# A change to a kernel

A Trainium2 kernel in raw Bass. Each change is traced through the code before it is run; then its result is given, and at the end why.

## The inputs

From the reference program:

~~~python
kernel_name = 'mk_seq_postln_d2_jaxref_r8_4bf7a7'
~~~

The reference program's inputs, by name, type and shape:

~~~text
L0_attn_x: float32 [4, 512, 128]
L0_attn_wq: float32 [1024, 128]
L0_attn_w_kv_down: float32 [64, 128]
L0_attn_w_k_up: float32 [1024, 64]
L0_attn_w_v_up: float32 [1024, 64]
L0_attn_wo: float32 [128, 1024]
L0_ffn_keys: float32 [16, 128]
L0_ffn_w1: float32 [16, 512, 128]
L0_ffn_b1: float32 [16, 512]
L0_ffn_w2: float32 [16, 128, 512]
L0_ffn_b2: float32 [16, 128]
L0_ffn_rw: float32 [16, 128]
L0_ffn_rb: float32 [16]
L1_attn_Wq: float32 [128, 128]
L1_attn_Wk: float32 [128, 128]
L1_attn_Wv: float32 [128, 128]
L1_ffn_wqkv: float32 [2, 128, 1536]
L1_ffn_q_scale: float32 [2, 64]
L1_ffn_k_scale: float32 [2, 64]
L1_ffn_wo: float32 [2, 512, 128]
L1_ffn_ln_g: float32 [2, 128]
L1_ffn_ln_b: float32 [2, 128]
L1_ffn_w1: float32 [2, 128, 682]
L1_ffn_b1: float32 [2, 682]
L1_ffn_w2: float32 [2, 341, 128]
L1_ffn_b2: float32 [2, 128]
~~~

## The kernel

This version passes the check below. Parts that the changes do not touch are left out, as marked.

~~~python
from collections import namedtuple
from contextlib import ExitStack
import numpy as np
import concourse.bass as bass
from concourse import mybir
ALU = mybir.AluOpType
ACT = mybir.ActivationFunctionType
AX = mybir.AxisListType
F32 = mybir.dt.float32
BF16 = mybir.dt.bfloat16
F32R = mybir.dt.float32r
I32 = mybir.dt.int32
U32 = mybir.dt.uint32
P = 128
NB = 4
S = 512
D = 128
TPB = S // P
NT = NB * TPB
EPS = 1e-5
HD0 = 64
NP0 = 8
# ... lines 23 to 25 left out
NE = 16
FF = 512
FB = FF // P
# ... lines 29 to 35 stand in the diff
NH1 = 16
HD1 = 8
QUADS = NH1 // 4
# ... lines 39 to 48 left out
class Preloaded:
    def __init__(self, nc, ctx, io):
        self.loads = []
        def tile(name, shape, dt=F32):
            return ctx.enter_context(nc.sbuf_tensor("pre_" + name, shape, dt))
# ... lines 54 to 87 left out
class HeadTiles:
    def __init__(self, nc, ctx):
        def sb(name, shape, dt=F32):
            return ctx.enter_context(nc.sbuf_tensor("a_" + name, shape, dt))
# ... lines 92 to 114 left out
def front(nc, ctx, io, keep, heads, y):
    def sb(name, shape, dt=F32):
        return ctx.enter_context(nc.sbuf_tensor("m_" + name, shape, dt, side="right"))
    def sem(name):
        return nc.alloc_semaphore("a_" + name)
    ps = keep["ps"]
# ... lines 121 to 123 left out
    x, xT, ident = keep["x"], keep["xT"], keep["ident"]
    first, head = keep["first"], keep["head"]
    identb = first.identb
    wqk, wvo, wkT, wd, wdT, wv, woT = heads.wqk, heads.wvo, heads.wkT, heads.wd, heads.wdT, heads.wv, heads.woT
    cos, sin, cmask, lat = heads.cos, heads.sin, heads.cmask, heads.lat
    qk_c, qk_s, qk_r, qkT = heads.qk_c, heads.qk_s, heads.qk_r, heads.qkT
    negmax, den, rden, rden_x = heads.negmax, heads.den, heads.rden, heads.rden_x
# ... lines 131 to 137 stand in the diff
    xr = sb("xr", [P, RING, ROW])
    yo = sb("yo", [P, RING, D])
# ... lines 140 to 142 left out
    before = sb("before", [P, P])
    upto = sb("upto", [P, NE, NE])
    tile_no = sb("tile_no", [P, 2])
    iota, region, keysT, rwT, rb = (sb(n, [P, NE]) for n in ("iota", "region", "keysT", "rwT", "rb"))
    b2 = sb("b2", [NE, D])
    stats = sb("stats", [P, 2, NT, 6])
# ... lines 149 to 156 stand in the diff
    top = sb("top", [P, TPB, 8])
    topi = sb("topi", [P, TPB, 8], U32)
    topf, tops, tope = (sb(n, [P, TPB, TOPK]) for n in ("topf", "tops", "tope"))
    topz, topr = (sb(n, [P, TPB]) for n in ("topz", "topr"))
    hit, hitw, hitp = (sb(n, [P, TPB, TOPK, NE]) for n in ("hit", "hitw", "hitp"))
    gates = sb("gates", [P, TPB, NE])
    gatesT = sb("gatesT", [NE, S])
    sel = sb("sel", [P, TPB, NE])
    seen = sb("seen", [P, TPB + 1, NE])
    pos = sb("pos", [P, TPB, NE])
    slotf = sb("slotf", [P, TPB, TOPK])
# ... lines 168 to 180 stand in the diff
    const_ld = sem("const_ld")
    lat_ld = sem("lat_ld")
# ... lines 183 to 208 left out
    y_add = sem("y_add")
    id_ld = sem("id_ld")
    fill_ld = sem("fill_ld")
    w2_ld = sem("w2_ld")
    consts = sem("consts")
# ... lines 214 to 216 left out
    stats_done = sem("stats_done")
    mv_done = sem("mv_done")
    norm_step = sem("norm_step")
    rstd_done = sem("rstd_done")
# ... lines 221 to 223 left out
    rows_done = sem("rows_done")
# ... lines 225 to 233 left out
    rank_ev = sem("rank_ev")
    slot_step = sem("slot_step")
    slot_done = sem("slot_done")
    sent = sem("sent")
# ... lines 238 to 244 stand in the diff
    b2_add = sem("b2_add")
    w1_ld = [sem(f"w1_ld{k}") for k in range(WRING)]
# ... lines 247 to 251 left out
    gelu_done = sem("gelu_done")
    down_mm = sem("down_mm")
# ... lines 254 to 260 stand in the diff
    NLATER = 3
    NROUTE = 9
    NFILL = NE + 2
    NI = NP0 * NB
    SCALE = HD0 ** -0.5
    GATE = 11
    LASTB = NB - 1
# ... lines 268 to 271 left out
        return ps[:, 1 + (NU * n + 2 * p + j) % 3, :]
    def tiles(b):
# ... lines 274 to 283 stand in the diff
    def _(sp):
        def load(dst, src, done):
            sp.dma_start(dst, src).then_inc(done, 16)
        def load_later(dst, src):
            sp.dma_start(dst, src).then_inc(o_ld, 16)
# ... lines 289 to 302 left out
        for dst, src in ((keysT, "keysT"), (rwT, "rwT"), (iota, "iota"), (region, "region"), (b2, "b2"),
                         (before, "before"), (tile_no, "tile_no")):
# ... lines 305 to 307 left out
        for dst, src in ((first.wq, "c_wqT"), (first.wk, "c_wkT"), (first.wv, "c_wvT"), (first.rot, "c_rot")):
            load(dst[:, :], io[src], head_ld)
        load(w2[:, :, :], io["w2T"], w2_ld)
        for e in range(NE):
            load(rows_d[e * NT * P:(e + 1) * NT * P, :].rearrange("(t p) c -> t (p c)", p=P),
                 io["pad"][e:e + 1, :].broadcast_to([NT, P * ROW]), fill_ld)
# ... lines 314 to 320 stand in the diff
                load(rows[:, :, :, D:D + 1], io["ids"][:, tiles(b), :, None], id_ld)
        def table_out(k):
            sp.wait_ge(tab_done, k + 1)
            sp.dma_start(tab_d[k], tab[:, k, :]).then_inc(tab_st, 16)
# ... lines 325 to 361 stand in the diff
        for k in range(RING):
            sp.wait_ge(y_sent[k], 16 * ((NTILE - 1 - k) // RING + 1))
        for b in range(NB):
            sp.dma_start(y[:, b, :, :, :], y_d[b * S * TOPK:(b + 1) * S * TOPK, :]
                         .rearrange("(t p k) d -> p t k d", p=P, k=TOPK)).then_inc(y_ld[b], 16)
        sp.wait_ge(pre_ld, 16 * len(loads))
    @block.gpsimd
    def _(pool):
# ... lines 370 to 375 left out
        def widen(n):
            pool.wait_ge(recip, n + 1)
            wait_past(pool, r_mm, n)
            nc.gpsimd.tensor_tensor(rden_x[:, :].rearrange("p (u d) -> p u d", u=NU),
                                    rden[:, :, None].broadcast_to([P, NU, LAT]),
                                    ones[:, None, 0:LAT].broadcast_to([P, NU, LAT]), ALU.mult).then_inc(r_wide, 1)
        def deviation(i, b):
            t = tiles(b)
# ... lines 384 to 396 stand in the diff
            nc.gpsimd.tensor_tensor(keys_x2[:, :], keysT[:, :], keysT[:, :], ALU.add).then_inc(route_step, 1)
            pool.wait_ge(route_step, 2)
            nc.gpsimd.tensor_tensor(router[:, :], keys_x2[:, :], rwT[:, :], ALU.add).then_inc(route_step, 1)
        def copy_rows(b, ts):
            pool.wait_ge(norm_done, b + 1)
            wait_past(pool, sent, 16 * TPB * TOPK * b)
# ... lines 403 to 451 stand in the diff
                if h == 1:
                    deviation(0, b)
                if h == 2:
# ... lines 455 to 475 stand in the diff
        act.wait_ge(set_mm, 1)
        nc.scalar.activation(wqk[:, :, P:2 * P], ps[:, 2:4, :].rearrange("p a (h n) -> p (a h) n", n=P),
                             ACT.Copy).then_inc(set_ev, 1)
        def copy_qkT(n, w):
            act.wait_ge(qkT_mm, 2 * n + w + 1)
            nc.scalar.activation(qkT[:, n % 2, w, :], qk_ps, ACT.Copy).then_inc(qkT_ev, 1)
        def exp(n, p, j):
# ... lines 483 to 486 left out
            nc.scalar.activation(prob[:, u % 4, 0:width(p)], score_ps(n, p, j)[:, 0:width(p)], ACT.Exp,
                                 bias=negmax[:, u:u + 1],
                                 accum_out=den[:, n % 2, 2 * i + j:2 * i + j + 1]).then_inc(exp_done, 1)
        def copy_pT(n, p):
            act.wait_ge(pT_mm, NU * n + 2 * p + 2)
            nc.scalar.activation(probT[:, 1, 0:width(p)], ps[:, 5, 0:width(p)], ACT.Copy).then_inc(pT_ev[1], 1)
        def copy_o(n):
            act.wait_ge(o_mm, n + 1)
            wait_past(act, o_norm, n)
            nc.scalar.activation(o_sb[:, :], o_ps, ACT.Copy).then_inc(o_ev, 1)
        def normalise(b):
# ... lines 498 to 504 stand in the diff
            nc.scalar.activation(xT[:, b, :], m_ps, ACT.Copy).then_inc(turn_ev, 1)
# ... lines 506 to 508 left out
        def copy_gates(b):
            act.wait_ge(gT_mm, b + 1)
            nc.scalar.activation(gatesT[:, :], ps[0:NE, 7, :], ACT.Copy).then_inc(gT_ev, 1)
        def gelus(j):
            act.wait_ge(up_mm, j + 1)
            wait_past(act, down_mm, j - 1)
# ... lines 515 to 523 stand in the diff
            b, h = routed(n)
# ... lines 525 to 561 left out
        for j in range(NTILE):
            if j == 1:
                normalise(LASTB)
            gelus(j)
            if j == 3:
                copy_xT(LASTB)
            if j == 6:
# ... lines 569 to 581 stand in the diff
    def _(dve):
        dve.wait_ge(q_ld, 32)
        nc.vector.tensor_scalar(wqk[:, 0, 0:P], wqk[:, 0, 0:P], SCALE, None, ALU.mult).then_inc(wq_scaled, 1)
        nc.vector.tensor_scalar(wqk[:, 1:NP0, 0:P], wqk[:, 1:NP0, 0:P], SCALE, None, ALU.mult
                                ).then_inc(wq_scaled, 1)
        dve.wait_ge(rope_ld, 32)
        def rope(n, w):
            h = HD0 // 2
            src = qk_ps.rearrange("p (t g d) -> p t g d", t=TPB, d=HD0)
# ... lines 591 to 612 left out
        def normalise(n):
# ... lines 614 to 616 left out
            nc.vector.tensor_tensor(oT[:, :], m_ps, o_sb[:, :], ALU.mult).then_inc(o_norm, 1)
        def add_y(n):
            dve.wait_ge(y_mm, n + 1)
            wait_past(dve, y_add, n)
            ts = tiles(n // NP0)
            nc.vector.tensor_tensor(x[:, ts, :], m_ps.rearrange("p (t d) -> p t d", d=D), x[:, ts, :],
                                    ALU.add).then_inc(y_add, 1)
# ... lines 624 to 633 stand in the diff
            ins.then_inc(mv_done, 1)
        def route_bias():
            dve.wait_ge(sq_mm, 1)
            nc.vector.tensor_tensor(rbias[:, :], rb[:, :], ps[:, 7, 0:NE], ALU.subtract).then_inc(bias_done, 1)
# ... lines 638 to 682 left out
        def take_ranks(b):
            dve.wait_ge(rank_mm, b + 1)
            nc.vector.tensor_tensor(pos[:, :, :], m_ps[:, 0:TPB * NE].rearrange("p (t e) -> p t e", e=NE),
                                    region[:, None, :].broadcast_to([P, TPB, NE]), ALU.add).then_inc(slot_step, 1)
            nc.vector.tensor_copy(count[:, b % 2, :], m_ps[:, TPB * NE:(TPB + 1) * NE]).then_inc(rank_ev, 1)
        def slots(b):
            dve.wait_ge(slot_step, 3 * b + 1)
            nc.vector.tensor_tensor(hitp[:, :, :, :], hit[:, :, :, :],
                                    pos[:, :, None, :].broadcast_to([P, TPB, TOPK, NE]), ALU.mult
                                    ).then_inc(slot_step, 1)
            dve.wait_ge(slot_step, 3 * b + 2)
# ... lines 694 to 755 stand in the diff
            nc.vector.tensor_tensor(x[:, tiles(b), :], m_ps.rearrange("p (t d) -> p t d", d=D), x[:, tiles(b), :],
                                    ALU.add).then_inc(b2_add, 1)
# ... lines 758 to 761 left out
        def weigh(j):
            dve.wait_ge(down_mm, j + 1)
            if j >= RING:
# ... lines 765 to 787 stand in the diff
        for n in range(NI):
# ... lines 789 to 821 left out
            if b >= 0:
                if h == 0:
                    moments(0, b)
                if h == 3:
                    tops_of(b)
                if h == 4:
# ... lines 828 to 835 stand in the diff
        normalise(NI - 1)
        add_y(NI - 1)
        copy_xg(1)
        moments(0, LASTB)
        for j in range(NTILE):
# ... lines 841 to 843 left out
            if j == 5:
                take_logits(LASTB)
                tops_of(LASTB)
            if j == 6:
                weights(LASTB)
            if j == 8:
# ... lines 850 to 880 stand in the diff
        def project(n, w):
            if w:
                pe.wait_ge(rope_mul, 2 * n + 1)
            else:
                wait_past(pe, qkT_ev, 2 * n)
            b, h = n // NP0, n % NP0
            for t in range(TPB):
                ins = nc.tensor.matmul(qk_ps[:, t * P:(t + 1) * P], xT[:, b, t * P:(t + 1) * P],
                                       wqk[:, h, w * P:(w + 1) * P], start=True, stop=True)
            ins.then_inc(qk_mm, 1)
# ... lines 891 to 972 left out
        def value_weights():
# ... lines 974 to 978 left out
                                           start=True, stop=True)
# ... lines 980 to 986 stand in the diff
            pe.wait_ge(norm_done, b + 1)
            pe.wait_ge(y_add, NP0 * (b + 1) + 1 if b < LASTB else NI)
            for t in range(TPB):
                ins = nc.tensor.transpose(m_ps[:, t * P:(t + 1) * P], x[:, b * TPB + t, :], ident[:, :])
# ... lines 991 to 1030 left out
        def up(j):
            pe.wait_ge(w1_ld[j % WRING], 16 * (j // WRING + 1))
            pe.wait_ge(xg_ev, j + 1)
            if j < 2:
                pe.wait_ge(exp_done, NU * NI)
            else:
                pe.wait_ge(gelu_done, FB * (j - 1))
            for f in range(FB):
                ins = nc.tensor.matmul(up_ps(j, f), w1[:, j % WRING, f * P:(f + 1) * P], xgT[:, j % 2, :],
# ... lines 1040 to 1049 stand in the diff
            else:
                pe.wait_ge(down_ev, j - 1)
            pe.wait_ge(gelu_done, FB * (j + 1))
            for f in range(FB):
                ins = nc.tensor.matmul(down_ps(j), hid[:, j % 2, f, :],
# ... lines 1055 to 1066 stand in the diff
        key_weights()
        pe.wait_ge(set_ev, 1)
        project(0, 1)
# ... lines 1070 to 1134 left out
        for j in range(NTILE):
# ... lines 1136 to 1144 left out
            if j == 7:
                ranks(LASTB)
            if j == 10:
                turn_gates(LASTB)
# ... lines 1149 to 1171 stand in the diff
        self.nc, self.keep, self.ps = nc, keep, keep["ps"]
        def sb(name, shape, dt=F32):
            return ctx.enter_context(nc.sbuf_tensor("c_sb_" + name, shape, dt))
        def sem(name):
            return nc.alloc_semaphore("c_" + name)
# ... lines 1177 to 1197 left out
    def project(self, pe, m, w):
        first = self.keep["first"]
        if m and w:
            pe.wait_ge(self.st_done, 3)
        self.nc.tensor.matmul(self.product(m, w), (first.wq, first.wk)[w][:, m * P:(m + 1) * P],
                              self.keep["xT"][:, 0, :], start=True, stop=True).then_inc(self.qk_mm, 1)
# ... lines 1204 to 1221 left out
    def leading(self, act, m, w):
# ... lines 1223 to 1226 left out
        self.nc.scalar.activation(self.lead[:, w, :], self.product(m, w), ACT.Copy,
                                  scale=self.keep["first"].rot[:, c:c + 1]).then_inc(self.lead_ev, 1)
# ... lines 1229 to 1231 left out
    def remain(self, dve, m, w):
        dve.wait_ge(self.lead_ev, 2 * m + w + 1)
        c = (2 * w + 1) * NB
        self.nc.vector.scalar_tensor_tensor(self.st[:, w, m, :], self.product(m, w), self.keep["first"].rot[:, c:c + 1],
                                            self.lead[:, w, :], ALU.mult, ALU.subtract).then_inc(self.st_done, 1)
    def maxima(self, dve, k):
        g = 2 * (k % 2)
        dve.wait_ge(self.max_mm, 2 * k + 2)
        self.nc.vector.tensor_reduce(self.negmax[:, 0, k // 2, g:g + 2],
                                     self.ps[:, self.bank(k, 0):self.bank(k, 0) + 2, :], AX.X, ALU.max, negate=True
                                     ).then_inc(self.max_done, 2)
# ... lines 1243 to 1249 left out
def attention1(nc, keep, tiles):
    def sb(name, shape, dt=F32):
        return tiles.tile("c_sb_" + name, shape, dt)
    def sem(name):
        return nc.alloc_semaphore("c_" + name)
    ps = keep["ps"]
# ... lines 1256 to 1258 left out
    head = keep["head"]
# ... lines 1260 to 1263 left out
    first = keep["first"]
# ... lines 1265 to 1277 left out
    x, xT, xs, ident = keep["x"], keep["xT"], keep["xT_full"], keep["ident"]
# ... lines 1279 to 1291 left out
    stats_done = sem("stats_done")
    mv_done = sem("mv_done")
    var_done = sem("var_done")
    rstd_done = sem("rstd_done")
# ... lines 1296 to 1303 left out
    AHEAD = 11
    SCALE = HD1 ** -0.5
# ... lines 1306 to 1315 left out
    def wait_bank(pe, turn, i):
        last = turn - 1
# ... lines 1318 to 1331 left out
    def gpsimd(pool, local):
# ... lines 1333 to 1353 left out
        def deviation(b):
            t = slice(b * TPB, (b + 1) * TPB)
            pool.wait_ge(mv_done, b + 1)
            nc.gpsimd.tensor_tensor(n_var[:, t], n_mv[:, t, 1], eps[:, :], ALU.add).then_inc(var_done, 1)
            pool.wait_ge(var_done, b + 1)
            nc.gpsimd.tensor_tensor(n_rstd[:, t], n_var[:, t], neg_half[:, :], ALU.pow).then_inc(rstd_done, 1)
        def save(b):
            ts = slice(b * TPB, (b + 1) * TPB)
# ... lines 1362 to 1377 left out
    def scalar(act, local):
# ... lines 1379 to 1392 left out
        def exps(e):
# ... lines 1394 to 1396 left out
            for i in range(2):
                act.wait_ge(e_mm, 2 * e + i + 1)
                nc.scalar.activation(pT[:, m % 2, g + i, t, :], ps[:, pair(exp_turn(e)).start + i, :], ACT.Exp,
                                     scale=SCALE).then_inc(exp_done, 1)
# ... lines 1401 to 1448 left out
    def vector(dve, local, tables):
        def remain(m, w):
            dve.wait_ge(lead_ev, 2 * m + w + 1)
            if m >= 4:
                dve.wait_ge(e_mm, 2 * NUNIT * (m - 3))
            c = (2 * w + 1) * NB + m // QUADS
            nc.vector.scalar_tensor_tensor(st[:, w, m % 4, :], m_ps, rot[:, c:c + 1], lead[:, w, :],
                                           ALU.mult, ALU.subtract).then_inc(st_done, 1)
        def maxima(k):
            m, t, g = split(k)
            if k % NUNIT == 0 and m >= 2:
                dve.wait_ge(sh_step, 2 * (m - 1))
            for i in range(2):
                dve.wait_ge(max_mm, 2 * k + i + 1)
                nc.vector.tensor_reduce(negmax[:, m % 2, t, g + i:g + i + 1], ps[:, pair(max_turn(k)).start + i, :],
                                        AX.X, ALU.max, negate=True).then_inc(max_done, 1)
# ... lines 1465 to 1482 left out
        def moments(b):
            dve.wait_ge(x_add, QUADS * (b + 1))
            for n in range(b * TPB, (b + 1) * TPB):
                nc.vector.bn_stats(n_stats[:, n, :], x[:, n, :]).then_inc(stats_done, 1)
            dve.wait_ge(stats_done, TPB * (b + 1))
            for n in range(b * TPB, (b + 1) * TPB):
                ins = nc.vector.bn_aggr(n_mv[:, n, :], n_stats[:, n, :])
            ins.then_inc(mv_done, 1)
# ... lines 1491 to 1552 left out
    def tensor(pe, local):
        def project(m, w):
            b, q = m // QUADS, m % QUADS
            pe.wait_ge(st_done, 2 * m + w)
            if m >= 5 and w == 0:
                pe.wait_ge(att_done, m - 4)
            nc.tensor.matmul(m_ps, (wq, wk)[w][:, q * P:(q + 1) * P], xT[:, b, :],
                             start=True, stop=True).then_inc(qk_mm, 1)
# ... lines 1561 to 1726 left out
def local_attention(nc, keep, tiles, layer):
# ... lines 1728 to 1736 left out
    def sb(name, shape):
        return tiles.tile("l_sb_" + name, shape)
    def sem(name):
        return nc.alloc_semaphore(f"l{layer}_" + name)
    ps = keep["ps"]
# ... lines 1742 to 1772 left out
    x, xs, ident = keep["x"], keep["xT_full"], keep["ident"]
    inited = sem("inited")
    tab_done = sem("tab_done")
# ... lines 1776 to 1803 left out
    y_add = sem("y_add")
    def tab(tile, t, a, b):
# ... lines 1806 to 1864 left out
    def scalar(act):
# ... lines 1866 to 1898 left out
        def exps(n, t, k):
# ... lines 1900 to 1903 left out
            for i in range(2):
                u = head(k, i)
                ins = nc.scalar.activation(prob[:, k % 2, keys(t, i)], ps[:, 2 + k % 2, keys(t, i)], ACT.Exp,
                                           bias=negmax[:, u:u + 1], scale=rn[:, t, u:u + 1], accum_out=den[:, t % 2, u:u + 1])
# ... lines 1908 to 2212 left out
    def sb(name, shape):
        return tiles.tile("g_sb_" + name, shape)
    def sem(name):
        return nc.alloc_semaphore(f"g{layer}_" + name)
    ps = keep["ps"]
# ... lines 2218 to 2220 left out
    stats = sb("stats", [P, NT, 6])
    mv = sb("mv", [P, NT, 2])
    var = sb("var", [P, NT])
    rstd = sb("rstd", [P, NT])
# ... lines 2225 to 2230 left out
    x, x3, ident = keep["x"], keep["x3"], keep["ident"]
# ... lines 2232 to 2240 left out
    stats_done = sem("stats_done")
    mv_done = sem("mv_done")
    var_done = sem("var_done")
    rstd_done = sem("rstd_done")
# ... lines 2245 to 2252 left out
    y_add = sem("y_add")
# ... lines 2254 to 2272 left out
        def deviation(b):
            t = slice(b * TPB, (b + 1) * TPB)
            pool.wait_ge(mv_done, b + 1)
            nc.gpsimd.tensor_tensor(var[:, t], mv[:, t, 1], eps[:, :], ALU.add).then_inc(var_done, 1)
            pool.wait_ge(var_done, b + 1)
            nc.gpsimd.tensor_tensor(rstd[:, t], var[:, t], neg_half[:, :], ALU.pow).then_inc(rstd_done, 1)
# ... lines 2279 to 2334 left out
        def moments(b):
            dve.wait_ge(h_mm, b + 1)
            for t in range(TPB):
                nc.vector.bn_stats(stats[:, b * TPB + t, :], ps[:, 1, t * P:(t + 1) * P]).then_inc(stats_done, 1)
            dve.wait_ge(stats_done, TPB * (b + 1))
            for t in range(TPB):
                ins = nc.vector.bn_aggr(mv[:, b * TPB + t, :], stats[:, b * TPB + t, :])
            ins.then_inc(mv_done, 1)
# ... lines 2343 to 2524 left out
    tiles = Tiles(nc, ctx)
# ... lines 2526 to 2613 left out
def program(nc, io, out):
    with ExitStack() as ctx:
        def tile(name, shape, dt=F32):
            return ctx.enter_context(nc.sbuf_tensor("keep_" + name, shape, dt))
        ps = ctx.enter_context(nc.psum_tensor("ps", [P, 8, 512], F32))
        xT_full = tile("xT", [P, NB, S + 1])
        first = First(*(tile(n, [P, QUADS * P]) for n in ("wq", "wk")), tile("wv", [P, P]), tile("rot", [P, 4 * NB]),
                      tile("identb", [P, P], BF16))
        keep = dict(ps=ps, x=tile("x", [P, NT, D]), ident=tile("ident", [P, P]),
                    xT_full=xT_full, xT=xT_full[:, :, 1:S + 1], first=first)
        with nc.cleanup_on_exit(), ExitStack() as shared:
# ... lines 2625 to 2634 left out
            keep["x3"] = shared.enter_context(nc.sbuf_tensor("keep_x3", [P, NT, D], F32))
# ... lines 2636 to 2648 left out
    c["iota"] = np.tile(np.arange(NE, dtype=f32), (P, 1))
    c["region"] = np.tile(np.arange(NE, dtype=f32) * NT * P, (P, 1))
    c["upto"] = np.tile(np.tri(NE, dtype=f32).reshape(1, NE, NE), (P, 1, 1))
# ... lines 2652 to 2661 left out
    first = np.where(np.arange(HD0) < HD0 // 2, -1, 1).astype(f32)
# ... lines 2663 to 2672 left out
    scale = (base[None, :] ** power[:, None]).astype(f32)
    scale = np.concatenate([scale, scale], 1)
# ... lines 2675 to 2727 left out
~~~

## The check

Each version is built for the chip and then run in the instruction-level simulator with its race detector on. The run must end, and the outputs must be finite and agree with the reference within bounds. A version can fail by a data race, a semaphore race, a deadlock, NaN or inf, wrong values, a read of memory that it has not written, or a refusal by the build. The simulator fills memory that was never written with NaN and refuses most reads of bytes that still belong to an earlier tile. The race detector takes semaphore waits and drains, with what follows from them, as order. Queue order serves between TensorE's matmuls and transposes, except in the row-tile case below; on another engine it does not order a compute instruction's write after an earlier compute instruction's read, whatever the distance. It also counts as data races, when nothing orders them, two engines on one PSUM bank and 32-partition quadrant, reads included; two matmuls from different row tiles of one tiling mode into one bank and quadrant; and two Pool instructions in which different Q7 cores both read or both write the same 16 partitions, the cores being counted from each operand's start partition. A wait on an engine's compute instruction covers its earlier compute instructions. Most reads of SBUF or PSUM bytes last written under another tensor's name are refused, padding included.

## Change 1, to the kernel above

~~~diff
--- before.py
+++ after.py
@@ -29,7 +29,8 @@
 TOPK = 4
 PADID = NB * S * TOPK
 NTILE = (NB * S * TOPK - NE) // P + NE
-EARLY = ((NB - 1) * S * TOPK - NE * (P - 1)) // P
+PARTS = (16, 16, NTILE - 32)
+AHEAD = 4
 ROW = D + 2
 RING = 12
 WRING = 4
@@ -131,7 +132,7 @@
     prob, probT, o_sb, oT = heads.prob, heads.probT, heads.o_sb, heads.oT
     rows_d = nc.dram_tensor("m_rows_d", ((NE * NT + NE) * P, ROW), F32).ap()
     y_d = nc.dram_tensor("m_y_d", (NB * S * TOPK + 2 * NE * P, D), F32).ap()
-    tab_d = nc.dram_tensor("m_tab_d", (2, P, 2), I32).ap()
+    tab_d = nc.dram_tensor("m_tab_d", (len(PARTS), P, 2), I32).ap()
     w2 = sb("w2", [P, NE * FB, D])
     w1 = sb("w1", [P, WRING, FF + FB])
     rows = sb("rows", [P, TPB, TOPK, ROW])
@@ -149,8 +150,8 @@
     mv = sb("mv", [P, 2, NT, 2])
     var = sb("var", [P, 2, NT])
     rstd = sb("rstd", [P, 2, NT])
-    nmean = sb("nmean", [P, NT])
-    nbias = sb("nbias", [P, NT])
+    nmean = sb("nmean", [P, 2, NT])
+    nbias = sb("nbias", [P, 2, NT])
     eps, neg_half, neg_one = (sb(n, [P, TPB]) for n in ("eps", "neg_half", "neg_one"))
     keys_x2, keys_sq, router, rbias = (sb(n, [P, NE]) for n in ("keys_x2", "keys_sq", "router", "rbias"))
     logits = sb("logits", [P, TPB, NE])
@@ -168,13 +169,13 @@
     slot = sb("slot", [P, TPB, TOPK], U32)
     count = sb("count", [P, 2, NE])
     t_int = sb("t_int", [P, 2, NE], I32)
-    t_n, t_sum, t_past, t_skip, t_left, t_done = (sb(n, [P, NE]) for n in ("t_n", "t_sum", "t_past", "t_skip", "t_left",
-                                                                           "t_done"))
+    t_n, t_sum, t_past, t_skip, t_left, t_done, t_here, t_from, t_use = (
+        sb(n, [P, NE]) for n in ("t_n", "t_sum", "t_past", "t_skip", "t_left", "t_done", "t_here", "t_from", "t_use"))
     t_mul = sb("t_mul", [P, NE, NE])
     t_e, t_x, t_a, t_i = (sb(n, [P, 1]) for n in ("t_e", "t_x", "t_a", "t_i"))
     t_out = sb("t_out", [P, 2])
-    tab = sb("tab", [P, 2, 2], I32)
-    tab_row = sb("tab_row", [1, 2, 2 * P], I32)
+    tab = sb("tab", [P, len(PARTS), 2], I32)
+    tab_row = sb("tab_row", [1, len(PARTS), 2 * P], I32)
     q_ld = sem("q_ld")
     k_ld = sem("k_ld")
     rope_ld = sem("rope_ld")
@@ -238,7 +239,7 @@
     tab_step = sem("tab_step")
     tab_done = sem("tab_done")
     tab_st = sem("tab_st")
-    tab_ld = [sem(f"tab_ld{k}") for k in range(2)]
+    tab_ld = [sem(f"tab_ld{k}") for k in range(len(PARTS))]
     gT_mm = sem("gT_mm")
     gT_ev = sem("gT_ev")
     b2_mm = sem("b2_mm")
@@ -254,7 +255,7 @@
     down_ev = sem("down_ev")
     y_ld = [sem(f"y_ld{b}") for b in range(NB)]
     sum_step = sem("sum_step")
-    sum_done = [sem(f"sum_done{b}") for b in range(NB)]
+    sum_done = sem("sum_done")
     fin_norm = sem("fin_norm")
     fin_mm = sem("fin_mm")
     fin_ev = sem("fin_ev")
@@ -274,10 +275,20 @@
         return slice(b * TPB, (b + 1) * TPB)
     def routed(n):
         return n // NP0 - 1, n % NP0
+    def first_of(k):
+        return sum(PARTS[:k])
+    def part_of(j):
+        k = max(k for k in range(len(PARTS)) if j >= first_of(k))
+        return k, j - first_of(k)
+    def table_at(j, c):
+        k, i = part_of(j)
+        return tab_row[0:1, k, 2 * i + c:2 * i + c + 1]
     def xg_ps(j):
         return ps[:, 5 * (j % 2), 0:P]
     def up_ps(j, f):
         return ps[:, 1 + j % 2, f * P:(f + 1) * P]
+    def sum_ps(b):
+        return ps[:, 5 + 2 * ((b + 1) % 2), :]
     def down_ps(j):
         return ps[:, 3 + j % 2, 0:P]
     @block.sync
@@ -314,7 +325,7 @@
         load(rows_d[NE * NT * P:(NE * NT + NE) * P, :].rearrange("(e p) c -> e (p c)", p=P), io["pad"][NE:2 * NE, :], fill_ld)
         load(y_d[0:NT * TOPK * P, :].rearrange("(t p) d -> t p d", p=P), io["zeros"].broadcast_to([NT * TOPK, P, D]),
              fill_ld)
-        for b in range(NB):
+        def ids_in(b):
             if b:
                 sp.wait_ge(sent, 16 * TPB * TOPK * b)
             with nc.allow_non_contiguous_dma(reason="one number a row"):
@@ -325,37 +336,51 @@
         def table_in(k):
             sp.wait_ge(tab_st, 16 * (k + 1))
             sp.dma_start(tab_row[0:1, k, :], tab_d[k].rearrange("(a p) c -> a (p c)", a=1)).then_inc(tab_ld[k], 16)
-        def table_at(j, c):
-            k, i = (0, j) if j < EARLY else (1, j - EARLY)
-            return tab_row[0:1, k, 2 * i + c:2 * i + c + 1]
-        def fetch(j):
+        def fetch_w1(j):
             e = sp.value_load(table_at(j, 0), min_val=0, max_val=NE - 1)
             if j >= WRING:
                 sp.wait_ge(gelu_done, FB * (j - WRING + 1))
             sp.dma_start(w1[:, j % WRING, :], io["w1T"][:, bass.ds(e, 1), :].rearrange("d a f -> d (a f)")
                          ).then_inc(w1_ld[j % WRING], 16)
+        def fetch_rows(j):
             t = sp.value_load(table_at(j, 1), min_val=0, max_val=NE * NT + NE - 1)
             if j >= RING:
                 sp.wait_ge(y_sent[j % RING], 16 * (j // RING))
             sp.dma_start(xr[:, j % RING, :], rows_d.rearrange("(t p) c -> t p c", p=P)[bass.ds(t, 1), :, :]
                          .rearrange("a p c -> (a p) c")).then_inc(xr_ld[j % RING], 16)
+        ids_in(0)
+        ids_in(1)
+        ids_in(2)
         table_out(0)
         table_in(0)
         sp.wait_ge(fill_ld, 16 * NFILL)
-        sp.wait_ge(sent, 16 * TPB * TOPK * LASTB)
         sp.wait_ge(tab_ld[0], 16)
+        for j in range(AHEAD):
+            fetch_rows(j)
+        for j in range(WRING):
+            fetch_w1(j)
+        ids_in(LASTB)
         loads = keep["pre"].loads
         for j in range(NTILE):
-            if j == EARLY - 12:
+            if j == 2:
+                sp.wait_ge(y_add, NI)
                 table_out(1)
-            if j == EARLY - 6:
+            if j == 5:
                 table_in(1)
-            if j == EARLY:
+            if j + AHEAD == first_of(1):
+                sp.wait_ge(sent, 16 * TPB * TOPK * LASTB)
+                sp.wait_ge(tab_ld[1], 16)
+            if j + AHEAD == first_of(2) - 6:
+                table_out(2)
+            if j + AHEAD == first_of(2) - 3:
+                table_in(2)
+            if j + AHEAD == first_of(2):
                 sp.wait_ge(sent, 16 * TPB * TOPK * NB)
-                sp.wait_ge(tab_ld[1], 16)
-            fetch(j)
-            if j == 4:
-                sp.wait_ge(y_add, NI)
+                sp.wait_ge(tab_ld[2], 16)
+            if j + AHEAD < NTILE:
+                fetch_rows(j + AHEAD)
+            if WRING <= j:
+                fetch_w1(j)
             if 0 <= j - 4 < len(loads):
                 dst, src = loads[j - 4]
                 sp.dma_start(dst, src).then_inc(pre_ld, 16)
@@ -384,13 +409,11 @@
             r = NB * i + b
             pool.wait_ge(mv_done, r + 1)
             nc.gpsimd.tensor_tensor(var[:, i, t], mv[:, i, t, 1], eps[:, :], ALU.add).then_inc(norm_step, 1)
-            if i == 0:
-                nc.gpsimd.tensor_tensor(nmean[:, t], mv[:, 0, t, 0], neg_one[:, :], ALU.mult).then_inc(norm_step, 1)
-            pool.wait_ge(norm_step, 2 * (b + 1) if i == 0 else 2 * NB + b + 1)
+            nc.gpsimd.tensor_tensor(nmean[:, i, t], mv[:, i, t, 0], neg_one[:, :], ALU.mult).then_inc(norm_step, 1)
+            pool.wait_ge(norm_step, 2 * (r + 1))
             nc.gpsimd.tensor_tensor(rstd[:, i, t], var[:, i, t], neg_half[:, :], ALU.pow).then_inc(rstd_done, 1)
-            if i == 0:
-                pool.wait_ge(rstd_done, 2 * b + 1)
-                nc.gpsimd.tensor_tensor(nbias[:, t], nmean[:, t], rstd[:, 0, t], ALU.mult).then_inc(rstd_done, 1)
+            pool.wait_ge(rstd_done, 2 * r + 1)
+            nc.gpsimd.tensor_tensor(nbias[:, i, t], nmean[:, i, t], rstd[:, i, t], ALU.mult).then_inc(rstd_done, 1)
         def route_weights():
             pool.wait_ge(route_ld, 16 * NROUTE)
             nc.gpsimd.tensor_tensor(keys_sq[:, :], keysT[:, :], keysT[:, :], ALU.mult).then_inc(route_step, 1)
@@ -403,49 +426,50 @@
             for t in ts:
                 nc.gpsimd.tensor_copy(rows[:, t, :, 0:D],
                                       x[:, b * TPB + t, None, :].broadcast_to([P, TOPK, D])).then_inc(rows_done, 1)
-        def send(b, ts):
-            pool.wait_ge(slot_done, b + 1)
-            pool.wait_ge(rows_done, TPB * (b + 1))
-            pool.wait_ge(id_ld, 16 * (b + 1))
-            pool.wait_ge(fill_ld, 16 * NFILL)
-            for t in ts:
-                for k in range(TOPK):
-                    nc.gpsimd.indirect_dma_start(
-                        out=rows_d, out_offset=bass.IndirectOffsetOnAxis(ap=slot[:, t, k:k + 1], axis=0),
-                        in_=rows[:, t, k, :], in_offset=None).then_inc(sent, 16)
+        def send(b, first, last):
+            if first == 0:
+                pool.wait_ge(slot_done, b + 1)
+                pool.wait_ge(rows_done, TPB * (b + 1))
+                pool.wait_ge(id_ld, 16 * (b + 1))
+                pool.wait_ge(fill_ld, 16 * NFILL)
+            for i in range(first, last):
+                t, k = i // TOPK, i % TOPK
+                nc.gpsimd.indirect_dma_start(
+                    out=rows_d, out_offset=bass.IndirectOffsetOnAxis(ap=slot[:, t, k:k + 1], axis=0),
+                    in_=rows[:, t, k, :], in_offset=None).then_inc(sent, 16)
+        def send_some(n, i):
+            b, h = n // NP0 - 1, n % NP0
+            at = 6 * (h - 6) + 2 * i
+            if h < 6:
+                b, at = b - 1, 12 + 2 * i
+            if b >= 0 and (h >= 6 or h == 0) and at < TPB * TOPK:
+                send(b, at, at + 2)
         def send_out(j):
             pool.wait_ge(down_ev, j + 1)
             nc.gpsimd.indirect_dma_start(
                 out=y_d, out_offset=bass.IndirectOffsetOnAxis(ap=xr[:, j % RING, D:D + 1].bitcast(U32), axis=0),
                 in_=yo[:, j % RING, :], in_offset=None).then_inc(y_sent[j % RING], 16)
-        def add_parts(b):
-            pool.wait_ge(y_ld[b], 16)
-            pool.wait_ge(b2_add, NB)
-            nc.gpsimd.tensor_tensor(y[:, b, :, 0:2, :], y[:, b, :, 0:2, :], y[:, b, :, 2:4, :], ALU.add
-                                    ).then_inc(sum_done[b], 1)
-            pool.wait_ge(sum_done[b], 1)
-            nc.gpsimd.tensor_tensor(y[:, b, :, 0, :], y[:, b, :, 0, :], y[:, b, :, 1, :], ALU.add
-                                    ).then_inc(sum_done[b], 1)
-            pool.wait_ge(sum_done[b], 2)
-            nc.gpsimd.tensor_tensor(x[:, tiles(b), :], x[:, tiles(b), :], y[:, b, :, 0, :], ALU.add
-                                    ).then_inc(sum_done[b], 1)
         rope_sum(0, 0)
         rope_sum(0, 1)
         nc.gpsimd.memset(eps[:, :], EPS).then_inc(consts, 1)
         nc.gpsimd.memset(neg_half[:, :], -0.5).then_inc(consts, 1)
         nc.gpsimd.memset(neg_one[:, :], -1.0).then_inc(consts, 1)
         nc.gpsimd.memset(seen[:, 0, :], 0.0).then_inc(consts, 1)
+        nc.gpsimd.memset(t_done[:, :], 0.0).then_inc(consts, 1)
         nc.gpsimd.memset(head.shp[:, :, :, :], 0.0).then_inc(head.shp_zero, 1)
         nc.gpsimd.memset(head.oneb[:, :], 1.0).then_inc(head.ones_set, 1)
-        pool.wait_ge(consts, 5)
+        pool.wait_ge(consts, 6)
         for n in range(NI):
             b, h = routed(n)
             if n + 1 < NI:
                 rope_sum(n + 1, 0)
+            send_some(n, 0)
             if n:
                 widen(n - 1)
+            send_some(n, 1)
             if n + 1 < NI:
                 rope_sum(n + 1, 1)
+            send_some(n, 2)
             if n == 2:
                 route_weights()
             if b >= 0:
@@ -455,21 +479,16 @@
                     copy_rows(b, (0, 1))
                 if h == 3:
                     copy_rows(b, (2, 3))
-                if h == 6:
-                    send(b, (0, 1))
-                if h == 7:
-                    send(b, (2, 3))
         widen(NI - 1)
         deviation(0, LASTB)
+        send(LASTB - 1, 12, TPB * TOPK)
         for j in range(NTILE):
             if j == 2:
                 copy_rows(LASTB, range(TPB))
             send_out(j)
-            if j == 8:
-                send(LASTB, range(TPB))
-        deviation(1, 0)
-        for b in range(1, NB):
-            add_parts(b)
+            if 8 <= j < 16:
+                send(LASTB, 2 * (j - 8), 2 * (j - 8) + 2)
+        for b in range(NB):
             deviation(1, b)
     @block.scalar
     def _(act):
@@ -498,7 +517,7 @@
             act.wait_ge(rstd_done, 2 * (b + 1))
             for t in range(b * TPB, (b + 1) * TPB):
                 ins = nc.scalar.activation(x[:, t, :], x[:, t, :], ACT.Identity, scale=rstd[:, 0, t:t + 1],
-                                           bias=nbias[:, t:t + 1])
+                                           bias=nbias[:, 0, t:t + 1])
             ins.then_inc(norm_done, 1)
         def copy_xT(b):
             act.wait_ge(turn_mm, b + 1)
@@ -515,9 +534,17 @@
             for f in range(FB):
                 nc.scalar.activation(hid[:, j % 2, f, :], up_ps(j, f), ACT.Gelu,
                                      bias=w1[:, j % WRING, FF + f:FF + f + 1]).then_inc(gelu_done, 1)
+        def finish_norm(b):
+            act.wait_ge(rstd_done, 2 * (NB + b + 1))
+            for t in range(TPB):
+                n = b * TPB + t
+                src = sum_ps(b)[:, t * P:(t + 1) * P] if b else x[:, n, :]
+                ins = nc.scalar.activation(x[:, n, :], src, ACT.Identity, scale=rstd[:, 1, n:n + 1],
+                                           bias=nbias[:, 1, n:n + 1])
+            ins.then_inc(fin_norm, 1)
         def copy_fin(b):
             act.wait_ge(fin_mm, b + 1)
-            nc.scalar.activation(xT[:, b, :], ps[:, 6 + b % 2, :], ACT.Copy).then_inc(fin_ev, 1)
+            nc.scalar.activation(xT[:, b, :], ps[:, 6, :], ACT.Copy).then_inc(fin_ev, 1)
         copy_qkT(0, 0)
         copy_qkT(0, 1)
         for n in range(NI):
@@ -569,13 +596,17 @@
                 exp_top(LASTB)
             if j == 11:
                 copy_gates(LASTB)
+        finish_norm(0)
         copy_fin(0)
         head.leading(act, 0, 0)
         head.leading(act, 0, 1)
         head.leading(act, 1, 0)
+        finish_norm(1)
         copy_fin(1)
         head.leading(act, 1, 1)
+        finish_norm(2)
         copy_fin(2)
+        finish_norm(3)
         copy_fin(3)
         head.copy_shift(act)
     @block.vector
@@ -624,10 +655,13 @@
         def moments(i, b):
             if i == 0:
                 dve.wait_ge(y_add, NP0 * (b + 1))
+            elif b == 0:
+                dve.wait_ge(sum_step, 3)
             else:
-                dve.wait_ge(sum_done[b], 3)
-            for t in range(b * TPB, (b + 1) * TPB):
-                nc.vector.bn_stats(stats[:, i, t, :], x[:, t, :]).then_inc(stats_done, 1)
+                dve.wait_ge(sum_done, b)
+            for t in range(TPB):
+                src = sum_ps(b)[:, t * P:(t + 1) * P] if i and b else x[:, b * TPB + t, :]
+                nc.vector.bn_stats(stats[:, i, b * TPB + t, :], src).then_inc(stats_done, 1)
             dve.wait_ge(stats_done, TPB * (NB * i + b + 1))
             for t in range(b * TPB, (b + 1) * TPB):
                 ins = nc.vector.bn_aggr(mv[:, i, t, :], stats[:, i, t, :])
@@ -694,62 +728,53 @@
             nc.vector.tensor_reduce(slotf[:, :, :], hitp[:, :, :, :], AX.X, ALU.add).then_inc(slot_step, 1)
             dve.wait_ge(slot_step, 3 * b + 3)
             nc.vector.tensor_copy(slot[:, :, :], slotf[:, :, :]).then_inc(slot_done, 1)
-        def whole(n, src, more, out):
-            nc.vector.tensor_scalar(t_int[:, 0, :], src, more, None, ALU.add).then_inc(tab_step, 1)
+        def table(k):
+            last = k == len(PARTS) - 1
+            n = 21 * k
+            dve.wait_ge(rank_ev, k + 2)
+            nc.vector.tensor_scalar(t_int[:, 0, :], count[:, (k + 1) % 2, :], float(P - 1 if last else 0), None, ALU.add
+                                    ).then_inc(tab_step, 1)
             dve.wait_ge(tab_step, n + 1)
             nc.vector.tensor_scalar(t_int[:, 1, :], t_int[:, 0, :], 7, None, ALU.arith_shift_right
                                     ).then_inc(tab_step, 1)
             dve.wait_ge(tab_step, n + 2)
-            nc.vector.tensor_copy(out, t_int[:, 1, :]).then_inc(tab_step, 1)
-        def place(n, left):
-            dve.wait_ge(tab_step, n)
-            nc.vector.tensor_tensor(t_mul[:, :, :], upto[:, :, :], left[:, None, :].broadcast_to([P, NE, NE]), ALU.mult
-                                    ).then_inc(tab_step, 1)
-            dve.wait_ge(tab_step, n + 1)
+            nc.vector.tensor_copy(t_n[:, :], t_int[:, 1, :]).then_inc(tab_step, 1)
+            dve.wait_ge(tab_step, n + 3)
+            nc.vector.tensor_tensor(t_left[:, :], t_n[:, :], t_done[:, :], ALU.subtract).then_inc(tab_step, 1)
+            dve.wait_ge(tab_step, n + 4)
+            nc.vector.tensor_tensor(t_mul[:, :, :], upto[:, :, :], t_left[:, None, :].broadcast_to([P, NE, NE]),
+                                    ALU.mult).then_inc(tab_step, 1)
+            dve.wait_ge(tab_step, n + 5)
             nc.vector.tensor_reduce(t_sum[:, :], t_mul[:, :, :], AX.X, ALU.add).then_inc(tab_step, 1)
-            dve.wait_ge(tab_step, n + 2)
+            dve.wait_ge(tab_step, n + 6)
             nc.vector.tensor_scalar(t_past[:, :], t_sum[:, :], tile_no[:, 0:1], None, ALU.is_le).then_inc(tab_step, 1)
-            dve.wait_ge(tab_step, n + 3)
+            dve.wait_ge(tab_step, n + 7)
             nc.vector.tensor_reduce(t_e[:, :], t_past[:, :], AX.X, ALU.add).then_inc(tab_step, 1)
-            nc.vector.tensor_tensor(t_skip[:, :], t_past[:, :], left, ALU.mult).then_inc(tab_step, 1)
-            dve.wait_ge(tab_step, n + 5)
+            nc.vector.tensor_tensor(t_skip[:, :], t_past[:, :], t_left[:, :], ALU.mult).then_inc(tab_step, 1)
+            dve.wait_ge(tab_step, n + 9)
             nc.vector.tensor_reduce(t_x[:, :], t_skip[:, :], AX.X, ALU.add).then_inc(tab_step, 1)
-            dve.wait_ge(tab_step, n + 6)
+            nc.vector.tensor_scalar(t_here[:, :], iota[:, :], t_e[:, 0:1], None, ALU.is_equal).then_inc(tab_step, 1)
+            dve.wait_ge(tab_step, n + 11)
             nc.vector.tensor_tensor(t_i[:, :], tile_no[:, 0:1], t_x[:, :], ALU.subtract).then_inc(tab_step, 1)
-        def early_table():
-            dve.wait_ge(rank_ev, LASTB)
-            whole(0, count[:, (LASTB - 1) % 2, :], 0.0, t_n[:, :])
-            place(3, t_n[:, :])
-            dve.wait_ge(tab_step, 10)
-            nc.vector.tensor_copy(t_out[:, 0:1], t_e[:, :]).then_inc(tab_step, 1)
+            nc.vector.tensor_tensor(t_from[:, :], t_here[:, :], t_done[:, :], ALU.mult).then_inc(tab_step, 1)
+            dve.wait_ge(tab_step, n + 13)
             nc.vector.scalar_tensor_tensor(t_out[:, 1:2], t_e[:, :], float(NT), t_i[:, :], ALU.mult, ALU.add
                                            ).then_inc(tab_step, 1)
-            nc.vector.tensor_tensor(t_left[:, :], t_n[:, :], t_sum[:, :], ALU.subtract).then_inc(tab_step, 1)
-            dve.wait_ge(tab_step, 13)
-            nc.vector.tensor_copy(tab[:, 0, :], t_out[:, :]).then_inc(tab_done, 1)
-            nc.vector.tensor_scalar(t_left[:, :], t_left[:, :], float(EARLY), 0.0, ALU.add, ALU.max
-                                    ).then_inc(tab_step, 1)
-            dve.wait_ge(tab_step, 14)
-            nc.vector.tensor_tensor(t_done[:, :], t_left[:, :], t_n[:, :], ALU.min).then_inc(tab_step, 1)
-        def late_table():
-            dve.wait_ge(rank_ev, NB)
-            whole(15, count[:, LASTB % 2, :], float(P - 1), t_n[:, :])
-            dve.wait_ge(tab_step, 18)
-            nc.vector.tensor_tensor(t_left[:, :], t_n[:, :], t_done[:, :], ALU.subtract).then_inc(tab_step, 1)
-            place(19, t_left[:, :])
-            dve.wait_ge(tab_step, 26)
-            nc.vector.tensor_scalar(t_past[:, :], iota[:, :], t_e[:, 0:1], None, ALU.is_equal).then_inc(tab_step, 1)
-            nc.vector.scalar_tensor_tensor(t_out[:, 1:2], t_e[:, :], float(NT), t_i[:, :], ALU.mult, ALU.add
-                                           ).then_inc(tab_step, 1)
+            nc.vector.tensor_reduce(t_a[:, :], t_from[:, :], AX.X, ALU.add).then_inc(tab_step, 1)
             nc.vector.tensor_scalar(t_out[:, 0:1], t_e[:, :], float(NE - 1), None, ALU.min).then_inc(tab_step, 1)
-            dve.wait_ge(tab_step, 29)
-            nc.vector.tensor_tensor(t_skip[:, :], t_past[:, :], t_done[:, :], ALU.mult).then_inc(tab_step, 1)
-            dve.wait_ge(tab_step, 30)
-            nc.vector.tensor_reduce(t_a[:, :], t_skip[:, :], AX.X, ALU.add).then_inc(tab_step, 1)
-            dve.wait_ge(tab_step, 31)
+            dve.wait_ge(tab_step, n + 16)
             nc.vector.tensor_tensor(t_out[:, 1:2], t_out[:, 1:2], t_a[:, :], ALU.add).then_inc(tab_step, 1)
-            dve.wait_ge(tab_step, 32)
-            nc.vector.tensor_copy(tab[:, 1, :], t_out[:, :]).then_inc(tab_done, 1)
+            dve.wait_ge(tab_step, n + 17)
+            nc.vector.tensor_copy(tab[:, k, :], t_out[:, :]).then_inc(tab_done, 1)
+            if not last:
+                nc.vector.tensor_tensor(t_use[:, :], t_left[:, :], t_sum[:, :], ALU.subtract).then_inc(tab_step, 1)
+                dve.wait_ge(tab_step, n + 18)
+                nc.vector.tensor_scalar(t_use[:, :], t_use[:, :], float(PARTS[k]), 0.0, ALU.add, ALU.max
+                                        ).then_inc(tab_step, 1)
+                dve.wait_ge(tab_step, n + 19)
+                nc.vector.tensor_tensor(t_use[:, :], t_use[:, :], t_left[:, :], ALU.min).then_inc(tab_step, 1)
+                dve.wait_ge(tab_step, n + 20)
+                nc.vector.tensor_tensor(t_done[:, :], t_done[:, :], t_use[:, :], ALU.add).then_inc(tab_step, 1)
         def add_b2(b):
             dve.wait_ge(b2_mm, b + 1)
             dve.wait_ge(rows_done, TPB * (b + 1))
@@ -765,23 +790,16 @@
                 dve.wait_ge(y_sent[j % RING], 16 * (j // RING))
             nc.vector.tensor_scalar(yo[:, j % RING, :], down_ps(j), xr[:, j % RING, D + 1:D + 2], None, ALU.mult
                                     ).then_inc(down_ev, 1)
-        def add_parts(b):
-            dve.wait_ge(y_ld[b], 16)
-            nc.vector.tensor_tensor(y[:, b, :, 0:2, :], y[:, b, :, 0:2, :], y[:, b, :, 2:4, :], ALU.add
-                                    ).then_inc(sum_done[b], 1)
-            dve.wait_ge(sum_done[b], 1)
-            nc.vector.tensor_tensor(y[:, b, :, 0, :], y[:, b, :, 0, :], y[:, b, :, 1, :], ALU.add
-                                    ).then_inc(sum_done[b], 1)
-            dve.wait_ge(sum_done[b], 2)
-            dve.wait_ge(b2_add, b + 1)
-            nc.vector.tensor_tensor(x[:, tiles(b), :], x[:, tiles(b), :], y[:, b, :, 0, :], ALU.add
-                                    ).then_inc(sum_done[b], 1)
-        def finish_norm(b):
-            dve.wait_ge(rstd_done, 2 * NB + b + 1)
-            for t in range(b * TPB, (b + 1) * TPB):
-                ins = nc.vector.tensor_scalar(x[:, t, :], x[:, t, :], mv[:, 1, t, 0:1], rstd[:, 1, t:t + 1],
-                                              ALU.subtract, ALU.mult)
-            ins.then_inc(fin_norm, 1)
+        def add_parts():
+            dve.wait_ge(y_ld[0], 16)
+            nc.vector.tensor_tensor(y[:, 0, :, 0:2, :], y[:, 0, :, 0:2, :], y[:, 0, :, 2:4, :], ALU.add
+                                    ).then_inc(sum_step, 1)
+            dve.wait_ge(sum_step, 1)
+            nc.vector.tensor_tensor(y[:, 0, :, 0, :], y[:, 0, :, 0, :], y[:, 0, :, 1, :], ALU.add
+                                    ).then_inc(sum_step, 1)
+            dve.wait_ge(sum_step, 2)
+            nc.vector.tensor_tensor(x[:, tiles(0), :], x[:, tiles(0), :], y[:, 0, :, 0, :], ALU.add
+                                    ).then_inc(sum_step, 1)
         rope(0, 0)
         rope(0, 1)
         dve.wait_ge(o_ld, 16 * NLATER)
@@ -828,8 +846,8 @@
                     weights(b)
                 if h == 5:
                     slots(b)
-                if h == 5 and b == LASTB - 1:
-                    early_table()
+                if h == 5 and b:
+                    table(b - 1)
         copy_pT(NI - 1, 3)
         reciprocal(NI - 1)
         copy_xg(0)
@@ -850,31 +868,25 @@
                 take_ranks(LASTB)
                 slots(LASTB)
             if j == 9:
-                late_table()
+                table(2)
             if j == 12:
                 add_b2(LASTB)
-        add_parts(0)
+        add_parts()
         moments(1, 0)
-        finish_norm(0)
+        moments(1, 1)
         dve.wait_ge(head_ld, 64)
         head.remain(dve, 0, 0)
         head.remain(dve, 0, 1)
+        head.remain(dve, 1, 0)
         head.maxima(dve, 0)
         head.maxima(dve, 1)
-        moments(1, 1)
-        head.remain(dve, 1, 0)
-        finish_norm(1)
+        moments(1, 2)
+        head.remain(dve, 1, 1)
         head.maxima(dve, 2)
         head.maxima(dve, 3)
-        moments(1, 2)
-        head.remain(dve, 1, 1)
-        finish_norm(2)
         moments(1, 3)
-        head.maxima(dve, 4)
-        head.maxima(dve, 5)
-        finish_norm(3)
-        head.maxima(dve, 6)
-        head.maxima(dve, 7)
+        for k in range(4, 8):
+            head.maxima(dve, k)
         head.shift(dve)
     @block.tensor
     def _(pe):
@@ -980,7 +992,7 @@
             ins.then_inc(set_mm, 1)
         def route_norms():
             pe.wait_ge(route_step, 3)
-            pe.wait_ge(consts, 5)
+            pe.wait_ge(consts, 6)
             pe.wait_ge(y_add, 3)
             nc.tensor.matmul(ps[:, 7, 0:NE], ones[:, :], keys_sq[:, :], start=True, stop=True).then_inc(sq_mm, 1)
         def turn(b):
@@ -1040,10 +1052,10 @@
                                        start=True, stop=True)
             ins.then_inc(up_mm, 1)
         def down(j):
-            k, i = (0, j) if j < EARLY else (1, j - EARLY)
+            k, i = part_of(j)
             if i == 0:
                 pe.wait_ge(tab_ld[k], 16)
-            e = pe.value_load(tab_row[0:1, k, 2 * i:2 * i + 1], min_val=0, max_val=NE - 1)
+            e = pe.value_load(table_at(j, 0), min_val=0, max_val=NE - 1)
             if j < 2:
                 pe.wait_ge(exp_done, NU * NI)
                 pe.wait_ge(pT_ev[0], 4 * NI)
@@ -1055,12 +1067,19 @@
                                        w2[:, bass.ds(e * FB + f, 1), :].rearrange("p a d -> p (a d)"),
                                        start=(f == 0), stop=(f == FB - 1))
             ins.then_inc(down_mm, 1)
+        def add_parts(b):
+            pe.wait_ge(y_ld[b], 16)
+            if b == 3:
+                pe.wait_ge(fin_norm, 2)
+            for k in range(TOPK):
+                nc.tensor.matmul(sum_ps(b), ident[:, :], y[:, b, :, k, :], start=(k == 0), stop=False)
+            nc.tensor.matmul(sum_ps(b), ident[:, :], x[:, tiles(b), :], start=False, stop=True).then_inc(sum_done, 1)
         def turn_fin(b):
             pe.wait_ge(fin_norm, b + 1)
-            if b >= 2:
-                pe.wait_ge(fin_ev, b - 1)
+            if b:
+                pe.wait_ge(fin_ev, b)
             for t in range(TPB):
-                ins = nc.tensor.transpose(ps[:, 6 + b % 2, t * P:(t + 1) * P], x[:, b * TPB + t, :], ident[:, :])
+                ins = nc.tensor.transpose(ps[:, 6, t * P:(t + 1) * P], x[:, b * TPB + t, :], ident[:, :])
             ins.then_inc(fin_mm, 1)
         pe.wait_ge(wq_scaled, 1)
         project(0, 0)
@@ -1149,23 +1168,26 @@
             if j == 11:
                 biases(LASTB)
         pe.wait_ge(head_ld, 64)
+        add_parts(1)
         turn_fin(0)
         pe.wait_ge(fin_ev, 1)
         head.project(pe, 0, 0)
         head.project(pe, 0, 1)
         head.project(pe, 1, 0)
+        add_parts(2)
         head.max_scores(pe, 0)
         head.max_scores(pe, 1)
         turn_fin(1)
+        head.project(pe, 1, 1)
         head.max_scores(pe, 2)
         head.max_scores(pe, 3)
-        head.project(pe, 1, 1)
-        turn_fin(2)
+        add_parts(3)
         head.max_scores(pe, 4)
         head.max_scores(pe, 5)
-        turn_fin(3)
+        turn_fin(2)
         head.max_scores(pe, 6)
         head.max_scores(pe, 7)
+        turn_fin(3)
         head.turn_shift(pe)
 class Head:
     def __init__(self, nc, ctx, keep):
~~~

### Trace

1. Hunks, in order.
   - EARLY becomes `PARTS = (16, 16, NTILE - 32)` and `AHEAD = 4`.
   - `tab_d`, `tab`, `tab_row` and `tab_ld` get three parts.
   - `nmean` and `nbias` gain a norm index; t_here, t_from and t_use are new.
   - `sum_done` becomes one semaphore.
   - New helpers: first_of, part_of and sum_ps (banks 5 and 7); table_at moves out of SP's block.
   - SP splits fetch into rows (four ahead) and w1, and moves `ids_in`.
   - Pool: deviation makes nbias for both norms, sends come in pairs, t_done gets a memset, add_parts goes.
   - ACT gains finish_norm.
   - DVE: moments reads PSUM, there is one `table(k)`, and add_parts covers batch 0 only.
   - PE: consts 6, part_of in down, add_parts by identity matmuls, and turn_fin only in bank 6.

2. Constants. NTILE = 8176 // 128 + 16 = 79, so PARTS = (16, 16, 47). Full tiles after two batches are at least (4096 - 16·127) / 128 = 16.1, so 16. After three they are at least 4112 / 128 = 32. Parts 0 and 1 therefore hold only full tiles of batches already counted.

3. `table(k)` steps with n = 21k. t_int +1 and +2, t_n +3, t_left +4, t_mul +5, t_sum +6, t_past +7, t_e +8, t_skip +9, t_x +10, t_here +11, t_i +12, t_from +13, t_out1 +14, t_a +15, t_out0 +16, the sum +17, t_use +18 to +20, t_done +21. Each wait equals the count before its reader. Is the copy from t_out into tab exposed to the next table's t_out write? It has tab_done only, but the wait for n+18 is on a later DVE instruction and covers it. t_left's last reader is +20, which is waited for.

4. Arithmetic. `t_use` = min(max(PART - tiles before, 0), left), the experts' share of the part. The tile is 16e + i + done[e]. For k = 2 an idle tile has e = 16, `t_here` matches nothing and t_a = 0. At least 64 tiles exist in all and 32 are done, so i ≤ 46 - 32 = 14 and t ≤ 270, under the limit 271. The w1 index is clipped to 15. Counts: table(0) reads count[1] with rank_ev ≥ 2, table(1) count[0] with 3, table(2) count[1] with 4. Batch parity agrees each time.

5. Who initialises t_done before table(0)? Pool's memset is followed by `pool.wait_ge(consts, 6)`, and all later widens come after that. The normalise chain reaches DVE through r_wide and the r_mm matmul well before n = 13. The fifth original consts increment is not printed; both printed waits move from 5 to 6 together.

6. Sends. n = 14 gives positions 0, 2, 4; n = 15 gives 6, 8, 10; n = 16 gives 12, 14, and 16 is rejected. Batch 2 starts at n = 30 and 31 and ends with `send(LASTB - 1, 12, TPB * TOPK)`. The last batch takes j = 8..15, two each: 16 sends. Can the wait for slot_done at n = 14, now before widen(13), lock? DVE issues slots(0) in trip 13, which by the printed tail order (normalise(NI - 1) after the loop) needs only widen(12). No cycle shows.

7. SP start. ids_in(2) waits sent ≥ 512, so batches 0 and 1 are in rows_d before fetch_rows(0..3). Then ids_in(3) waits 768. Those last sends stand behind deviation(0, 3), which needs DVE's moments(0, 3), behind copy_xg(0) and copy_xg(1). These need rows 0 and 1, and those loads are already issued. The possible deadlock is absent.

8. The old first fetch waited for 768; the new one does not. Does DVE now overwrite `slot` or `rows` while batch 2's scatter still reads them? fetch_rows(4) follows ids_in(LASTB)'s wait for 768, and xr_ld[4] lets PE turn tile 4. weights(3) at j = 6 and slots(3) at j = 8 on DVE come after tile 4's copy. Both are covered. In the main loop, copy_rows at h = 2 waits for the previous batch's sends, and the next widens carry this to DVE before h = 4 and 5.

9. SP loop. j = 2 waits y_add and writes tab_d[1], j = 5 reads it back, j = 12 waits 768 and tab_ld[1] before rows 16. j = 22 waits for table(2), made at DVE j = 9, with rows 25 and w1 21 already requested. j = 28 waits sent ≥ 1024, met by Pool j = 15, before rows 32. A ring case: at j = 8, fetch_rows(12) wants y_sent[0] ≥ 16, that is tile 0; at j = 74, rows 78 want tile 66. w1 is fetched to j - 1 by then. Reads of rows_d beside batch 3's scatter touch full tiles, so the rows are disjoint. PE waits tab_ld at j = 0, 16, 32.

10. deviation: r = 4i + b, with norm_step 2(r+1) and rstd_done 2r+1 then 2r+2. ACT's `2 * (NB + b + 1)` is the second one for i = 1.

11. PE add_parts reads x with `y_ld[b]` waited, and for b = 3 also `fin_norm`. Is b2's addition finished? y_ld follows all y_sent, which follow down_ev up to 79, and DVE's add_b2(3) at j = 12 precedes later weighs. Since a wait on an engine's compute instruction covers its earlier compute instructions, x is final. The same chain covers the b2_add wait dropped from DVE.

12. Banks. Sums: b = 1 in 5, b = 2 in 7, b = 3 in 5. xg in bank 5 is past through xg_ev. Batch 3 reuses bank 5 after `fin_norm ≥ 2`, which follows ACT's read and, through rstd_done, DVE's. As the Trainium skill's PSUM page says, collisions go by bank × quadrant; DVE and ACT reads of one sum are ordered through mv_done and rstd_done. The first matmul has start=True and one group owns the bank: 512 fp32 columns, exactly one bank. Bank 6 takes each turn_fin after `fin_ev ≥ b`. The head's product and score banks are left out. project(1, 1) waits st_done 3, after remain(1, 0), now ahead of maxima.

13. x writes. finish_norm(b) for b > 0 writes x after sum_done → stats → rstd, so PE has read x. bn_stats for batch 0 waits sum_step 3.

14. Tail deadlock. PE: sum 1, turn 0, projects, sum 2, max 0 and 1, turn 1, project(1, 1), max 2 and 3, sum 3. ACT's leading(1, 1) comes after copy_fin(1), and both have their PE producers ahead of max 2. DVE's remain(1, 1) follows, then maxima 2 and 3, then moments 3. turn 2 needs finish_norm(2), and moments 2 was already done. The line closes.

15. Operands. ACT and DVE may read PSUM. Identity and y are SBUF fp32 for PE; rhs is [P, 4, 128] against 512 output columns, equal in count. SBUF growth is about 1.4 KiB a partition, most of it tab_row; the total cannot be formed here.

16. Weighing. No fault followed from a printed line. The riskiest access is sum_ps in banks 5 and 7 beside the head's unseen banks; inside the printed code `pe.wait_ge(fin_norm, 2)` closes its reuse. The earlier row fetch is closed by ids_in(LASTB). The forecast is that it passes, with a bank race as the residual risk.

Verdict before the run: it passes the check (chance of passing: 77 in 100).

### Result

The version passed the check. It also gave the right result on a Trainium2 chip.

## Why change 1 passed

A near version failed with a semaphore race:

~~~text
SemaphoreRace: PE (I-15843) increments semaphore 220:a_sum_done from 1 to 2 and is not ordered after DVE (I-7240)'s wait for it >= 1, which can be met by DVE (I-7238) (incremented it to 1) and also by this update: on hardware the wait may pass after either.
~~~

From that version to this one:

~~~diff
--- before.py
+++ after.py
@@ -656,6 +656,8 @@
             if i == 0:
                 dve.wait_ge(y_add, NP0 * (b + 1))
+            elif b == 0:
+                dve.wait_ge(sum_step, 3)
             else:
-                dve.wait_ge(sum_done, b + 1)
+                dve.wait_ge(sum_done, b)
             for t in range(TPB):
                 src = sum_ps(b)[:, t * P:(t + 1) * P] if i and b else x[:, b * TPB + t, :]
@@ -798,5 +800,5 @@
             dve.wait_ge(sum_step, 2)
             nc.vector.tensor_tensor(x[:, tiles(0), :], x[:, tiles(0), :], y[:, 0, :, 0, :], ALU.add
-                                    ).then_inc(sum_done, 1)
+                                    ).then_inc(sum_step, 1)
         rope(0, 0)
         rope(0, 1)
~~~

The place where the near version broke is the final sum, now split between DVE and PE. Batch 0 is added on DVE, batches 1 to 3 on PE by `nc.tensor.matmul(sum_ps(b), ident[:, :], x[:, tiles(b), :], start=False, stop=True).then_inc(sum_done, 1)`. Before `add_parts(1)`, PE waits for `y_ld[1]` and head_ld; nothing makes it wait for DVE's batch 0 sum.

The near version let DVE's last addition increment `sum_done` too, and `moments(1, 0)` waited for `sum_done` ≥ 1. The message shows that wait: DVE I-7238 can meet it, and so can PE I-15843, whose increment is not ordered after it. A PE increment arriving first could release DVE before its own write to `x` completed.

Here the three DVE steps use `sum_step`, and `elif b == 0:` waits for `sum_step` ≥ 3. Among the printed lines PE alone increments `sum_done`, in queue order for b = 1, 2, 3, so `dve.wait_ge(sum_done, b)` names exactly one matmul. The rule, that a wait must not be one that either of two unordered increments can meet, comes from the message. This version passed in the simulator and gave the right result on the chip; the near version's effect on a chip is not run.

The trace in hindsight. The forecast was right, but the trace never asked which engines increment `sum_done`. Step 13 comes nearest with "bn_stats for batch 0 waits sum_step 3", used only to order `x`; steps 11 to 14 cover data, banks and deadlock.

Step 5, "well before n = 13", misplaces the reader: `table(0)` runs at h = 5 with b = 1, so n = 21. Step 15, "about 1.4 KiB": the printed tiles add 128 + 192 + 8 + 1024 = 1352 bytes, about 1.3 KiB.

The fifth consts increment (step 5), the place of DVE's `normalise` inside a trip (step 6), the place of tile 4's copy on DVE (step 8) and the head's banks (step 12) rested on left-out lines; the pass settles them for the simulator.

To carry over. When part of a summation moves to another engine, list every engine that increments each semaphore. If two unordered engines share one, check whether a wait for one's result can be met by the other's increment.
